# Moving the gate computation and the gated output weights, output bias and residual bias out of the prologue and into the attention pass

A Trainium2 kernel in raw Bass, reviewed for correctness before it was run.

## The reference

~~~python
import numpy as np
import jax
import jax.numpy as jnp
def _softmax(x, axis=-1):
    return jax.nn.softmax(x, axis=axis)
def _gelu(x):
    return jax.nn.gelu(x, approximate=True)
def _silu(x):
    return jax.nn.silu(x)
def _sigmoid(x):
    return jax.nn.sigmoid(x)
def _layernorm(x, axis=-1, eps=1e-05):
    m = jnp.mean(x, axis=axis, keepdims=True)
    v = jnp.var(x, axis=axis, keepdims=True)
    return (x - m) / jnp.sqrt(v + eps)
def _scatter_add(tgt, idx, src, axis=0):
    return tgt.at[idx].add(src)
def _segment_sum(src, seg, n):
    return jax.ops.segment_sum(src, seg, n)
kernel_name = 'mk_adaln_d1_jaxref_r8_dc63f4'
def setup_inputs(seed: int=0):
    np.random.seed(seed)
    _w = jnp.asarray
    def _L0_attn_setup():
        import jax, jax.numpy as jnp
        import numpy as np
        EMBED_DIM = 128
        NUM_HEADS = 16
        HEAD_DIM = EMBED_DIM // NUM_HEADS
        def apply_rope(x):
            B, T, H, D = x.shape
            half = D // 2
            theta = 10000.0 ** (-jnp.arange(half, dtype=x.dtype) / half)
            freqs = jnp.arange(T, dtype=x.dtype)[:, None] * theta[None, :]
            cos = freqs.reshape(1, T, 1, half)
            sin = jnp.sin(freqs).reshape(1, T, 1, half)
            cos = jnp.cos(freqs).reshape(1, T, 1, half)
            x1, x2 = (x[..., :half], x[..., half:])
            return jnp.concatenate([x1 * cos - x2 * sin, x1 * sin + x2 * cos], axis=-1)
        key = jax.random.key(seed)
        ks = jax.random.split(key, 9)
        s = 1.0 / np.sqrt(EMBED_DIM)
        inp = {'x': jax.random.normal(ks[0], (4, 256, EMBED_DIM), dtype=jnp.float32), 'Wq': jax.random.uniform(ks[1], (EMBED_DIM, EMBED_DIM), jnp.float32, -s, s), 'bq': jnp.zeros((EMBED_DIM,), jnp.float32), 'Wk': jax.random.uniform(ks[2], (EMBED_DIM, EMBED_DIM), jnp.float32, -s, s), 'bk': jnp.zeros((EMBED_DIM,), jnp.float32), 'Wv': jax.random.uniform(ks[3], (EMBED_DIM, EMBED_DIM), jnp.float32, -s, s), 'bv': jnp.zeros((EMBED_DIM,), jnp.float32), 'Wo': jax.random.uniform(ks[4], (EMBED_DIM, EMBED_DIM), jnp.float32, -s, s), 'bo': jnp.zeros((EMBED_DIM,), jnp.float32)}
        return inp
    _L0_attn_in = _L0_attn_setup()
    def _L0_ffn_setup():
        import jax, jax.numpy as jnp
        import numpy as np
        E = 16
        K = 4
        B, S, H, I = (4, 128, 128, 256)
        key = jax.random.key(seed)
        k0, k1, k2, k3 = jax.random.split(key, 4)
        scale = 0.02
        return {'hidden_states': jax.random.normal(k0, (B, S, H), jnp.float32), 'router_w': jax.random.normal(k1, (H, E), jnp.float32) * scale, 'router_b': jnp.zeros((E,), jnp.float32), 'w1': jax.random.normal(k2, (E, H, I), jnp.float32) * scale, 'b1': jnp.zeros((E, I), jnp.float32), 'w2': jax.random.normal(k3, (E, I, H), jnp.float32) * scale, 'b2': jnp.zeros((E, H), jnp.float32)}
    _L0_ffn_in = _L0_ffn_setup()
    _L0_c = _w((lambda *s: np.random.randn(*s).astype(np.float32) * 0.05)(2, 128))
    _L0_wmod = _w((lambda *s: np.random.randn(*s).astype(np.float32) * 0.05)(128, 6 * 128) * 128 ** (-0.5))
    _d = {'L0_attn_x': _L0_attn_in['x'], 'L0_attn_Wq': _L0_attn_in['Wq'], 'L0_attn_bq': _L0_attn_in['bq'], 'L0_attn_Wk': _L0_attn_in['Wk'], 'L0_attn_bk': _L0_attn_in['bk'], 'L0_attn_Wv': _L0_attn_in['Wv'], 'L0_attn_bv': _L0_attn_in['bv'], 'L0_attn_Wo': _L0_attn_in['Wo'], 'L0_attn_bo': _L0_attn_in['bo'], 'L0_ffn_router_w': _L0_ffn_in['router_w'], 'L0_ffn_router_b': _L0_ffn_in['router_b'], 'L0_ffn_w1': _L0_ffn_in['w1'], 'L0_ffn_b1': _L0_ffn_in['b1'], 'L0_ffn_w2': _L0_ffn_in['w2'], 'L0_ffn_b2': _L0_ffn_in['b2'], 'L0_c': _L0_c, 'L0_wmod': _L0_wmod}
    _x0 = _d['L0_attn_x']
    _d['L0_attn_x'] = jax.random.normal(jax.random.fold_in(jax.random.key(seed), 1), (2, 1024, 128), dtype=_x0.dtype)
    del _x0
    return _d
def reference(L0_attn_x, L0_attn_Wq, L0_attn_bq, L0_attn_Wk, L0_attn_bk, L0_attn_Wv, L0_attn_bv, L0_attn_Wo, L0_attn_bo, L0_ffn_router_w, L0_ffn_router_b, L0_ffn_w1, L0_ffn_b1, L0_ffn_w2, L0_ffn_b2, L0_c, L0_wmod):
    def _L0_attn_ref(x, Wq, bq, Wk, bk, Wv, bv, Wo, bo):
        import jax, jax.numpy as jnp
        import numpy as np
        EMBED_DIM = 128
        NUM_HEADS = 16
        HEAD_DIM = EMBED_DIM // NUM_HEADS
        def apply_rope(x):
            B, T, H, D = x.shape
            half = D // 2
            theta = 10000.0 ** (-jnp.arange(half, dtype=x.dtype) / half)
            freqs = jnp.arange(T, dtype=x.dtype)[:, None] * theta[None, :]
            cos = freqs.reshape(1, T, 1, half)
            sin = jnp.sin(freqs).reshape(1, T, 1, half)
            cos = jnp.cos(freqs).reshape(1, T, 1, half)
            x1, x2 = (x[..., :half], x[..., half:])
            return jnp.concatenate([x1 * cos - x2 * sin, x1 * sin + x2 * cos], axis=-1)
        B, T, C = x.shape
        H, D = (NUM_HEADS, HEAD_DIM)
        q = (x @ Wq.T + bq).reshape(B, T, H, D)
        k = (x @ Wk.T + bk).reshape(B, T, H, D)
        v = (x @ Wv.T + bv).reshape(B, T, H, D)
        q = apply_rope(q)
        k = apply_rope(k)
        scores = jnp.einsum('bthd,bshd->bhts', q, k) / np.sqrt(D).astype(x.dtype)
        attn = jax.nn.softmax(scores, axis=-1)
        out = jnp.einsum('bhts,bshd->bthd', attn, v).reshape(B, T, C)
        return out @ Wo.T + bo
    def _L0_ffn_ref(hidden_states, router_w, router_b, w1, b1, w2, b2):
        import jax, jax.numpy as jnp
        import numpy as np
        E = 16
        K = 4
        B, S, H, I = (4, 128, 128, 256)
        b, s, h = hidden_states.shape
        logits = hidden_states @ router_w + router_b
        probs = jax.nn.softmax(logits, axis=-1)
        topw, topi = jax.lax.top_k(probs, K)
        topw = topw / jnp.sum(topw, axis=-1, keepdims=True)
        combine = jnp.sum(jax.nn.one_hot(topi, E, dtype=hidden_states.dtype) * topw[..., None], axis=2)
        x = hidden_states.reshape(b * s, h)
        c = combine.reshape(b * s, E)
        def body(acc, expert):
            w1e, b1e, w2e, b2e, ce = expert
            hmid = jax.nn.gelu(x @ w1e + b1e, approximate=False)
            return (acc + (hmid @ w2e + b2e) * ce[:, None], None)
        out, _ = jax.lax.scan(body, jnp.zeros_like(x), (w1, b1, w2, b2, c.T))
        return out.reshape(b, s, h)
    x = L0_attn_x
    mod = (_silu(L0_c) @ L0_wmod).reshape(L0_c.shape[0], 6, 1, -1)
    sa, ca, ga, sb, cb, gb = (mod[:, 0], mod[:, 1], mod[:, 2], mod[:, 3], mod[:, 4], mod[:, 5])
    ga = (2 * (ga >= 0) - 1) * jnp.maximum(jnp.abs(ga), 0.25)
    gb = (2 * (gb >= 0) - 1) * jnp.maximum(jnp.abs(gb), 0.25)
    h = _layernorm(x, axis=-1) * (1 + ca) + sa
    x = x + ga * _L0_attn_ref(h, L0_attn_Wq, L0_attn_bq, L0_attn_Wk, L0_attn_bk, L0_attn_Wv, L0_attn_bv, L0_attn_Wo, L0_attn_bo)
    h = _layernorm(x, axis=-1) * (1 + cb) + sb
    x = x + gb * _L0_ffn_ref(h, L0_ffn_router_w, L0_ffn_router_b, L0_ffn_w1, L0_ffn_b1, L0_ffn_w2, L0_ffn_b2)
    return x
_drawn_inputs = setup_inputs
def setup_inputs(seed=0):
    import zlib
    import numpy as np
    out = dict(_drawn_inputs(seed))
    spreads = {'L0_attn_bq': (0.0, 0.8),
     'L0_attn_bk': (0.0, 0.8),
     'L0_attn_bv': (0.0, 0.59),
     'L0_attn_bo': (0.0, 0.322),
     'L0_ffn_router_b': (0.0, 0.8),
     'L0_ffn_b1': (0.0, 0.8),
     'L0_ffn_b2': (0.0, 0.631)}
    factors = {'L0_attn_Wq': 8.0,
     'L0_attn_Wk': 8.0,
     'L0_attn_Wv': 8.0,
     'L0_attn_Wo': 4.116,
     'L0_ffn_router_w': 4.826,
     'L0_ffn_w1': 8.0,
     'L0_ffn_w2': 8.0}
    for name, (base, spread) in spreads.items():
        noise = np.random.default_rng([zlib.crc32(name.encode()), seed]).standard_normal(out[name].shape)
        drawn = base * np.exp(spread * noise) if base else spread * noise
        out[name] = jnp.asarray(drawn.astype(out[name].dtype))
    for name, factor in factors.items():
        out[name] = (out[name] * factor).astype(out[name].dtype)
    return out
~~~

## The kernel before

This version passed the check below.

Parts that the change does not touch are left out, as marked.

~~~python
from contextlib import ExitStack
import concourse.bass as bass
from concourse import mybir
F32 = mybir.dt.float32
F32R = mybir.dt.float32r
BF16 = mybir.dt.bfloat16
ALU = mybir.AluOpType
ACT = mybir.ActivationFunctionType
AX = mybir.AxisListType
P = 128
B, T, C = 2, 1024, 128
H, D = 16, 8
E, I = 16, 256
TOPK = 4
TB = 512
NBLK = B * T // TB
NT = B * T // P
BT = TB // P
HG = 4
NG = H // HG
KT = T // P
NSTEP = NBLK * NG
VW = 32
TERMS = 6
ROWS = D * TERMS
SHIFT = 64
NSHIFT = 2
UNITS = KT * HG
MAXU = HG * BT
RING = 8
NBUF = 3
Q_ROWS = (slice(0, 5, 2), slice(1, 4, 2), slice(5, 6))
K_ROWS = (slice(3, 6), slice(0, 2), slice(2, 3))
ICH = I // P
EPS = 1e-5
LOOPS = (NSTEP - 4) // NBUF
MAX_PLAN = (2, 2, 2, 2, 2, 2, 2, 2)
SHIFT_AT = (3, 5, 6)
MAX_FROM = tuple(sum(MAX_PLAN[:k]) for k in range(KT + 1))
def block_program(nc: bass.Bass, x, wqkT, bqk, wvT, bv, woT, bo, router_w, router_b, w1, b1T, w2, b2,
                  cT, wmod, cos, sin, ident, identb, select, out):
    ctx = ExitStack()
    with ctx:
        def sb(name, shape, dt=F32):
            return ctx.enter_context(nc.sbuf_tensor(name, shape, dt))
        passing = ExitStack()
        projecting = ExitStack()
        def sbp(name, shape, dt=F32):
            return projecting.enter_context(nc.sbuf_tensor(name, shape, dt))
        def sba(name, shape, dt=F32):
            return passing.enter_context(nc.sbuf_tensor(name, shape, dt))
        def psum(name, shape, dt=F32):
            return ctx.enter_context(nc.psum_tensor(name, shape, dt))
        def sem(name):
            return ctx.enter_context(nc.semaphore(name))
        q_rows = nc.dram_tensor("q_rows", [NBLK, H * D, TERMS, TB], BF16, kind="Internal").ap()
        k_rows = nc.dram_tensor("k_rows", [B, H * D, TERMS, T], BF16, kind="Internal").ap()
# ... lines 58 to 64 left out
        bv_sb = sb("bv_sb", [P, C])
        wo_sb = sb("wo_sb", [P, C])
        wo_g = sb("wo_g", [P, B, C])
        bo_sb = sb("bo_sb", [P, C])
        bo_g = sb("bo_g", [P, B, C])
        cT_sb = sb("cT_sb", [P, B])
        silu_e = sb("silu_e", [P, B])
# ... lines 72 to 77 left out
        mod = sb("mod", [P, 6, B])
        raw_a = sb("raw_a", [P, B, C])
        sgn = sb("sgn", [P, B, C])
        mag = sb("mag", [P, B, C])
        ga_b = sb("ga_b", [P, B, C])
        gsgn = sb("gsgn", [P, B])
        gmag = sb("gmag", [P, B])
# ... lines 85 to 146 left out
        yT = sb("yT", [P, 2, TB])
        bank_s = [psum(f"bank_s{i}", [P, TB]) for i in range(2)]
        bank_m = [psum(f"bank_m{i}", [P, 2 * TB]) for i in range(2)]
        bank_o = psum("bank_o", [P, TB])
        bank_x = psum("bank_x", [P, TB])
        shift_psum = bank_x[:, :].bitcast(BF16)[SHIFT:SHIFT + NSHIFT, 0:TB]
        bank_w = [bank_m[0][:, 0:TB], bank_m[0][:, TB:2 * TB], bank_m[1][:, 0:TB], bank_x[:, :]]
        bank_e = [bank_s[0][:, :], bank_s[1][:, :]]
        bank_e_last = bank_e + [bank_m[1][:, TB:2 * TB]]
        bank_y = [bank_s[0][:, :], bank_s[1][:, :], bank_o[:, :], bank_x[:, :]]
        bank_h = [bank_m[0][:, 0:TB], bank_m[0][:, TB:2 * TB]]
        bank_c = [bank_m[1][:, 0:TB], bank_m[1][:, TB:2 * TB]]
        bank_r = bank_h
        in_mod = sem("in_mod")
        in_proj = sem("in_proj")
        in_consts = sem("in_consts")
        in_x = [sem(f"in_x{b}") for b in range(B)]
        in_rope = sem("in_rope")
# ... lines 165 to 171 left out
        silu_wide = sem("silu_wide")
        mod_mm = sem("mod_mm")
        mod_ok = sem("mod_ok")
        gate_ok = sem("gate_ok")
        ln_stat = sem("ln_stat")
        ln_mv = sem("ln_mv")
# ... lines 178 to 247 left out
        N_MOD = 12
        GROUPS = (range(0, NBLK - 1), range(NBLK - 1, NBLK))
        TOP_BASE = (0, 2 * (NBLK - 1) * BT + 8, 2 * NBLK * BT + 16)
        N_MODIN, N_PROJ, N_CONST, N_LATE = 2, 5, 5, 5
        N_ZEROED = 3 * NBUF + 2
        REGULAR = [(p, n) for p in range(2) for n in range(NBLK)]
        BEGINNING = [(0, n) for n in range(NBLK - 1)] + [(1, n) for n in range(NBLK - 2)] \
# ... lines 255 to 259 left out
        N_STORES = 3 * (1 + 2)
# ... lines 261 to 287 left out
        def cut_weights(pool, e, p, nth, used):
            pool.wait_ge(w_in[p], nth * 32)
            wait(pool, y_mm, used)
            pool.tensor_tensor(bias[p][:, :], b1_sb[:, bass.ds(e * ICH, ICH)], ones_w[:, 0:ICH],
                               ALU.mult).then_inc(bias_ok, 1)
            for w in range(2):
                pool.tensor_tensor(w_hi[p][:, w, :], w_st[p][:, w, :],
                                   ones_w[:, 0:1].broadcast_to([P, I]), ALU.mult).then_inc(w_hi_ok, 1)
                pool.wait_ge(w_hi_ok, e * 2 + (w + 1))
                pool.tensor_tensor(w_lo[p][:, w, :], w_st[p][:, w, :], w_hi[p][:, w, :].bitcast(F32),
# ... lines 298 to 300 left out
        def _(sp):
# ... lines 302 to 312 left out
            sp.dma_start(x_sb[:, KT:2 * KT, :], x_t[:, KT:2 * KT, :]).then_inc(in_x[1], 16)
            sp.dma_start(id_b[:, :], identb).then_inc(in_consts, 16)
            sp.dma_start(wo_sb[:, :], woT).then_inc(in_consts, 16)
            sp.dma_start(bo_sb[:, :], bo.partition_broadcast(P)).then_inc(in_consts, 16)
            sp.dma_start(rw_sb[:, :], router_w).then_inc(in_consts, 16)
            sp.dma_start(rb_sb[:, :], router_b.partition_broadcast(P)).then_inc(in_consts, 16)
            sp.wait_ge(zeroed, N_ZEROED)
            for p in range(NBUF):
# ... lines 321 to 348 left out
            load_weights(sp, 1, 1)
            with sp.Fori(1, E // 2) as pair:
                for p in range(2):
                    load_weights(sp, pair * 2 + p, p)
            o_t = out.rearrange("b (n p) c -> p (b n) c", p=P)
            for n in range(NBLK):
                sp.wait_ge(out_ok, n + 1)
                sp.dma_start(o_t[:, n * BT:(n + 1) * BT, :], x1[:, n * BT:(n + 1) * BT, :]).then_inc(stored, 16)
            sp.wait_ge(stored, 16 * NBLK)
        @block.gpsimd
        def _(pool):
            pool.memset(neg_half[:, :], -0.5).then_inc(const_ok, 1)
            pool.memset(ones_w[:, :], 1.0).then_inc(const_ok, 1)
            pool.memset(zrow[:, :], 0.0).then_inc(zeroed, 1)
            pool.memset(ones_row[:, :], 1.0).then_inc(zeroed, 1)
            pool.memset(Ks[0][:, :, :].bitcast(F32), 0.0).then_inc(zeroed, 1)
            pool.memset(Qs[0][:, :, :].bitcast(F32), 0.0).then_inc(zeroed, 1)
            pool.wait_ge(const_ok, 2)
            for b in range(B):
                pool.wait_ge(ln_eps, b + 1)
                r = slice(b * KT, (b + 1) * KT)
                pool.tensor_tensor(rstd[:, r], veps[:, r], neg_half[:, r], ALU.pow).then_inc(ln_rstd, 1)
            for p in range(1, NBUF):
                pool.memset(Ks[p][:, :, :].bitcast(F32), 0.0).then_inc(zeroed, 1)
                pool.memset(Qs[p][:, :, :].bitcast(F32), 0.0).then_inc(zeroed, 1)
            for p in range(NBUF):
                pool.memset(Vs[p][:, :, :, :], 0.0).then_inc(zeroed, 1)
            pool.wait_ge(zeroed, N_ZEROED)
            for p in range(NBUF):
                pool.memset(Vs[p][:, :, :, D:D + 1], 1.0).then_inc(vones_ok, 1)
            pool.wait_ge(vones_ok, NBUF)
            def cut(n, w):
                k = 2 * n + w
                part = (q_part, k_part)[w]
                pool.wait_ge(part_hi, k + 1)
                wait(pool, part_mid, k - 1)
                wait(pool, part_lo, k - 1)
                pool.tensor_tensor(rest[:, w, :], roped[:, w, :], part[:, 0, n, :], ALU.subtract).then_inc(part_rest, 1)
                pool.wait_ge(part_rest, k + 1)
                pool.wait_ge(part_mid, k + 1)
                pool.tensor_tensor(part[:, 2, n, :], rest[:, w, :], part[:, 1, n, :], ALU.subtract).then_inc(part_lo, 1)
            for n in range(NBLK):
                for w in range(2):
                    cut(n, w)
            pool.wait_ge(mod_ok, N_MOD)
            pool.wait_ge(in_consts, 16 * N_CONST)
            for b in range(B):
                pool.tensor_tensor(wo_g[:, b, :], wo_sb[:, :], ga_b[:, b, :], ALU.mult).then_inc(gate_ok, 1)
                pool.tensor_tensor(bo_g[:, b, :], bo_sb[:, :], ga_b[:, b, :], ALU.mult).then_inc(gate_ok, 1)
            def stage_v(b, m, p):
                wait(pool, pv_mm, (m - NBUF + 1) * KT)
                pool.tensor_copy(Vs[p][:, :, :, 0:D],
                                 v_all[:, b * KT:(b + 1) * KT, bass.ds((m & (NG - 1)) * (HG * D), HG * D)]
                                 .rearrange("p k (h d) -> p k h d", h=HG)).then_inc(v_staged, 1)
            for b in range(B):
                pool.wait_ge(v_ok, 2 * (b + 1))
                if b == 0:
                    pool.wait_ge(gate_ok, 2 * B)
                    for c in range(B):
                        r = slice(c * KT, (c + 1) * KT)
                        pool.tensor_tensor(x_sb[:, r, :], x_sb[:, r, :],
                                           bo_g[:, c, :].unsqueeze(1).broadcast_to([P, KT, C]), ALU.add).then_inc(xbias_ok, 1)
                by_steps(pool, b * 2 * NG, 2 * NG, lambda m, p, b=b: stage_v(b, m, p))
            pool.wait_ge(in_late, 16 * N_LATE)
            cut_weights(pool, 0, 0, 1, 0)
            cut_weights(pool, 1, 1, 1, 0)
            for gi, blocks in enumerate(GROUPS):
                pool.wait_ge(eps2, gi + 1)
                r = slice(blocks[0] * BT, (blocks[-1] + 1) * BT)
                pool.tensor_tensor(rstd[:, r], veps[:, r], neg_half[:, r], ALU.pow).then_inc(rstd2, 1)
            for p in range(2):
                cut_weights(pool, 2 + p, p, 2, BEGINNING.index((p, NBLK - 1)) + 1)
            with pool.Fori(2, E // 2) as pair:
                for p in range(2):
                    cut_weights(pool, pair * 2 + p, p, pair + 1, (pair * 2 + p - 1) * NBLK)
        @block.scalar
        def _(act):
            act.wait_ge(in_mod, 16 * N_MODIN)
            act.activation(silu_e[:, :], cT_sb[:, :], ACT.Exp, scale=-1.0).then_inc(silu_exp, 1)
            def modulate_h(n):
                b = n // 2
                act.wait_ge(xT_mm, n + 1)
                act.activation(hT[:, n * TB:(n + 1) * TB], bank_o[:, :], ACT.Identity,
                               bias=mod[:, 0, b:b + 1], scale=mod[:, 1, b:b + 1]).then_inc(hT_ok, 1)
            def first_parts(n):
                for w in range(2):
                    part = (q_part, k_part)[w]
                    act.wait_ge(rope_sum, 2 * n + w + 1)
                    act.copy(part[:, 0, n, :], roped[:, w, :]).then_inc(part_hi, 1)
                for w in range(2):
                    part = (q_part, k_part)[w]
                    act.wait_ge(part_rest, 2 * n + w + 1)
                    act.copy(part[:, 1, n, :], rest[:, w, :]).then_inc(part_mid, 1)
            act.wait_ge(mod_ok, 3)
            modulate_h(0)
            modulate_h(1)
            first_parts(0)
            modulate_h(2)
            modulate_h(3)
            for n in (1, 2, 3):
                first_parts(n)
# ... lines 450 to 520 left out
                if k == 0:
                    modulate_h2(NBLK - 1)
                if k == 1:
                    route_exp(1)
                if k == 3:
                    take_weights(NBLK - 1)
            with act.Fori(1, E // 2) as i:
                for k, (p, n) in enumerate(REGULAR):
                    expert_step(i * 2 + p, i * 2 * NBLK + k, k, p, n)
            for n in range(NBLK):
                act.wait_ge(y_mm, E * NBLK)
                wait(act, y_tr, n - 1)
                act.activation(yT[:, n % 2, :], bank_y[n], ACT.Copy, scale=gb_c[:, n // 2:n // 2 + 1]).then_inc(yT_ok, 1)
        @block.vector
        def _(dve):
            dve.memset(ext[:, :, :], -1.0).then_inc(ext_init, 1)
            dve.memset(combT[:, :], 0.0).then_inc(pad_init, 1)
            dve.memset(b2_parts[:, :, :], 0.0).then_inc(pad_init, 1)
            def statistics(b):
                dve.wait_ge(in_x[b], 16)
                for t in range(b * KT, (b + 1) * KT):
                    dve.bn_stats(stats[:, t, :], x_sb[:, t, :]).then_inc(ln_stat, 1)
                dve.wait_ge(ln_stat, (b + 1) * KT)
                for t in range(b * KT, (b + 1) * KT):
                    dve.bn_aggr(mv[:, t, :], stats[:, t, :]).then_inc(ln_mv, 1)
                dve.wait_ge(ln_mv, (b + 1) * KT)
                r = slice(b * KT, (b + 1) * KT)
                dve.tensor_scalar(veps[:, r], mv[:, r, 1], EPS, None, ALU.add).then_inc(ln_eps, 1)
            statistics(0)
            dve.wait_ge(silu_exp, 1)
            dve.tensor_scalar(silu_d[:, :], silu_e[:, :], 1.0, None, ALU.add).then_inc(silu_step, 1)
            dve.wait_ge(silu_step, 1)
            dve.reciprocal(silu_r[:, :], silu_d[:, :]).then_inc(silu_step, 1)
            dve.wait_ge(silu_step, 2)
            dve.tensor_tensor(silu_c[:, :], silu_r[:, :], cT_sb[:, :], ALU.mult).then_inc(silu_step, 1)
            dve.wait_ge(silu_step, 3)
            dve.wait_ge(const_ok, 2)
            for b in range(B):
                dve.tensor_scalar(silu_w[:, b, :], ones_w[:, :], silu_c[:, b:b + 1], None, ALU.mult).then_inc(silu_wide, 1)
            dve.wait_ge(mod_mm, 1)
            dve.tensor_copy(mod[:, :, :], bank_s[0][:, 0:6 * B].rearrange("p (j b) -> p j b", b=B)).then_inc(mod_ok, 1)
            dve.wait_ge(mod_ok, 1)
            for j in (1, 4):
                dve.tensor_scalar(mod[:, j, :], mod[:, j, :], 1.0, None, ALU.add).then_inc(mod_ok, 1)
            def gates():
                dve.wait_ge(mod_mm, 2)
                dve.tensor_copy(raw_a[:, :, :], bank_s[1][:, 0:B * C].rearrange("p (b c) -> p b c", b=B)).then_inc(mod_ok, 1)
                dve.wait_ge(mod_ok, 4)
                for base, raw, s2, mg, gate in ((4, raw_a[:, :, :], sgn[:, :, :], mag[:, :, :], ga_b[:, :, :]),
                                                (8, mod[:, 5, :], gsgn[:, :], gmag[:, :], gb_c[:, :])):
                    dve.tensor_scalar(s2, raw, 0.0, 2.0, ALU.is_ge, ALU.mult).then_inc(mod_ok, 1)
                    dve.scalar_tensor_tensor(out=mg, in0=raw, scalar=-1.0, in1=raw, op0=ALU.mult, op1=ALU.max).then_inc(mod_ok, 1)
                    dve.wait_ge(mod_ok, base + 2)
                    dve.tensor_scalar(mg, mg, 0.25, None, ALU.max).then_inc(mod_ok, 1)
                    dve.wait_ge(mod_ok, base + 3)
                    dve.scalar_tensor_tensor(out=gate, in0=s2, scalar=-1.0, in1=mg, op0=ALU.add, op1=ALU.mult).then_inc(mod_ok, 1)
            def normalise(b):
                dve.wait_ge(ln_rstd, b + 1)
                for t in range(b * KT, (b + 1) * KT):
                    dve.tensor_scalar(xn[:, t, :], x_sb[:, t, :], mv[:, t, 0:1], rstd[:, t:t + 1],
                                      ALU.subtract, ALU.mult).then_inc(ln_done, 1)
            def rope(n):
                half = slice((n % 2) * TB, (n % 2 + 1) * TB)
                for w in range(2):
                    k = 2 * n + w
                    wait(dve, rope_sum, k - 1)
                    dve.wait_ge(qk_mm, 2 * k + 1)
                    dve.scalar_tensor_tensor(out=rope_a[:, w, :], in0=bank_m[w][:, 0:TB], scalar=bqk_sb[:, 2 * w:2 * w + 1],
                                             in1=cos_sb[:, half], op0=ALU.add, op1=ALU.mult).then_inc(rope_half, 1)
                    dve.wait_ge(qk_mm, 2 * k + 2)
                    dve.scalar_tensor_tensor(out=rope_b[:, w, :], in0=bank_m[w][:, TB:2 * TB],
                                             scalar=bqk_sb[:, 2 * w + 1:2 * w + 2],
                                             in1=sin_sb[:, half], op0=ALU.add, op1=ALU.mult).then_inc(rope_half, 1)
                    dve.wait_ge(rope_half, 2 * k + 2)
                    wait(dve, part_hi, k - 1)
                    wait(dve, part_rest, k - 1)
                    dve.tensor_tensor(roped[:, w, :], rope_a[:, w, :], rope_b[:, w, :], ALU.add).then_inc(rope_sum, 1)
            def value_bias(n):
                dve.wait_ge(v_mm, n + 1)
                dve.tensor_tensor(v_all[:, n * BT:(n + 1) * BT, :], bank_x[:, :].rearrange("p (t c) -> p t c", t=BT),
                                  bv_sb[:, :].unsqueeze(1).broadcast_to([P, BT, C]), ALU.add).then_inc(v_ok, 1)
            statistics(1)
            normalise(0)
            normalise(1)
            dve.wait_ge(in_proj, 16 * N_PROJ)
            dve.wait_ge(in_rope, 32)
            rope(0)
            rope(1)
            value_bias(0)
            value_bias(1)
            rope(2)
            rope(3)
            value_bias(2)
            value_bias(3)
            gates()
            def maxima(m, q, r):
                dve.wait_ge(max_mm, m * MAXU + r + 1)
                wait(dve, shift_lo, (m - NBUF) * HG + r // BT + 1)
                dve.tensor_reduce(neg_max[q][:, r:r + 1], bank_m[r % 2][:, :], AX.X, ALU.max,
                                  negate=True).then_inc(max_ok, 1)
                if r % BT == BT - 1:
                    hh = r // BT
                    cols = slice(hh * BT, (hh + 1) * BT)
                    dve.wait_ge(max_ok, m * MAXU + r + 1)
                    wait(dve, shift_tr, (m - NBUF) * HG + hh + 1)
                    dve.tensor_copy(shift_parts[q][:, cols, 0], neg_max[q][:, cols]).then_inc(shift_hi, 1)
                    dve.wait_ge(shift_hi, m * HG + hh + 1)
                    dve.tensor_tensor(shift_parts[q][:, cols, 1], neg_max[q][:, cols], shift_parts[q][:, cols, 0],
                                      ALU.subtract).then_inc(shift_lo, 1)
            def divide(n, where):
                dve.wait_ge(o_tr, n + 1)
                wait(dve, attn_ok, n)
                o4 = bank_x[:, :].rearrange("p (t h w) -> p t h w", t=BT, h=HG)
                dve.reciprocal(rden[:, :].rearrange("p (t h) -> p t h", t=BT), o4[:, :, :, D]).then_inc(rden_ok, 1)
                dve.wait_ge(rden_ok, n + 1)
                dve.tensor_tensor(where, o4[:, :, :, 0:D],
                                  rden[:, :].rearrange("p (t h) -> p t h", t=BT).unsqueeze(3).broadcast_to([P, BT, HG, D]),
                                  ALU.mult).then_inc(attn_ok, 1)
            attn_g = attn[:, :, :].rearrange("p (n t) c -> p n t c", n=NBLK)
            def attn_at(n):
                return attn_g[:, bass.ds((n & (NSTEP - NG)) >> 2, 1), :, bass.ds((n & (NG - 1)) * (HG * D), HG * D)]\
                    .rearrange("p n t (h d) -> p (n t) h d", h=HG)
            def dve_step(n, p, first):
                for r in range(MAXU):
                    maxima(n + 1, (p + 1) % NBUF, r)
                    if r == 4 and not first:
                        divide(n - 1, attn_at(n - 1))
            def residual(gi):
                tiles = range(GROUPS[gi][0] * BT, (GROUPS[gi][-1] + 1) * BT)
                for n in GROUPS[gi]:
                    dve.wait_ge(wo_mm, n + 1)
                    dve.wait_ge(xbias_ok, B)
                    b = slice(n * BT, (n + 1) * BT)
                    dve.tensor_tensor(x1[:, b, :], bank_w[n].rearrange("p (t c) -> p t c", t=BT), x_sb[:, b, :],
                                      ALU.add).then_inc(x1_ok, 1)
                for n in GROUPS[gi]:
                    dve.wait_ge(x1_ok, n + 1)
                    for t in range(n * BT, (n + 1) * BT):
                        dve.bn_stats(stats[:, t, :], x1[:, t, :]).then_inc(st2, 1)
# ... lines 660 to 665 left out
            def normalise2(gi):
                dve.wait_ge(rstd2, gi + 1)
                for t in range(GROUPS[gi][0] * BT, (GROUPS[gi][-1] + 1) * BT):
                    dve.tensor_scalar(xn[:, t, :], x1[:, t, :], mv[:, t, 0:1], rstd[:, t:t + 1],
                                      ALU.subtract, ALU.mult).then_inc(xn2, 1)
            def low_half(n):
                dve.wait_ge(h2hi_ok, n + 1)
                cols = slice(n * TB, (n + 1) * TB)
                dve.tensor_tensor(h2_lo[:, cols], h2f[:, n, :], h2_hi[:, cols].bitcast(F32), ALU.subtract).then_inc(h2lo_ok, 1)
            def route(gi):
# ... lines 676 to 678 left out
                for n in GROUPS[gi]:
                    b = slice(n * BT, (n + 1) * BT)
                    dve.wait_ge(route_mm, n + 1)
                    dve.wait_ge(in_consts, 16 * N_CONST)
                    dve.tensor_tensor(logit[:, b, :], bank_w[n][:, 0:BT * E].rearrange("p (t e) -> p t e", t=BT),
                                      rb_sb[:, :].unsqueeze(1).broadcast_to([P, BT, E]), ALU.add).then_inc(logit_ok, 1)
                dve.wait_ge(logit_ok, GROUPS[gi][-1] + 1)
                dve.tensor_reduce(neg_lmax[:, r], logit[:, r, :], AX.X, ALU.max, negate=True).then_inc(lmax_ok, 1)
                dve.wait_ge(lmax_ok, 2 * gi + 1)
                dve.tensor_tensor(shifted[:, r, :], logit[:, r, :],
                                  neg_lmax[:, r].unsqueeze(2).broadcast_to([P, count, E]), ALU.add).then_inc(lmax_ok, 1)
            def choose(gi):
                tiles = range(GROUPS[gi][0] * BT, (GROUPS[gi][-1] + 1) * BT)
                count, r, base = len(tiles), slice(tiles[0], tiles[-1] + 1), TOP_BASE[gi]
                dve.wait_ge(rexp_ok, gi + 1)
                for t in tiles:
                    dve.max(top8[:, t, :], ext[:, t, :]).then_inc(top_ok, 1)
                dve.wait_ge(top_ok, base + count)
                dve.memset(top8[:, r, TOPK:8], -1.0).then_inc(top_ok, 1)
                dve.wait_ge(top_ok, base + count + 1)
                for t in tiles:
                    dve.match_replace(marked[:, t, :], top8[:, t, :], ext[:, t, :], -2.0).then_inc(top_ok, 1)
            def weigh(gi):
                tiles = range(GROUPS[gi][0] * BT, (GROUPS[gi][-1] + 1) * BT)
                count, r, base = len(tiles), slice(tiles[0], tiles[-1] + 1), TOP_BASE[gi]
                dve.wait_ge(top_ok, base + 2 * count + 1)
                dve.scalar_tensor_tensor(out=chosen[:, r, :], in0=marked[:, r, 0:E], scalar=-2.0, in1=ext[:, r, 0:E],
                                         op0=ALU.is_equal, op1=ALU.mult).then_inc(top_ok, 1)
                dve.wait_ge(top_ok, base + 2 * count + 2)
                dve.tensor_reduce(csum[:, r], chosen[:, r, :], AX.X, ALU.add).then_inc(top_ok, 1)
                dve.wait_ge(top_ok, base + 2 * count + 3)
                dve.reciprocal(crec[:, r], csum[:, r]).then_inc(top_ok, 1)
                dve.wait_ge(top_ok, base + 2 * count + 4)
                dve.tensor_tensor(comb[:, r, :], chosen[:, r, :], crec[:, r].unsqueeze(2).broadcast_to([P, count, E]),
                                  ALU.mult).then_inc(comb_ok, 1)
                dve.wait_ge(comb_ok, gi + 1)
                dve.tensor_copy(comb_parts[:, r, 0, :], comb[:, r, :]).then_inc(top_ok, 1)
                dve.wait_ge(top_ok, base + 2 * count + 5)
                dve.tensor_tensor(comb_r[:, r, :], comb[:, r, :], comb_parts[:, r, 0, :], ALU.subtract).then_inc(top_ok, 1)
                dve.wait_ge(top_ok, base + 2 * count + 6)
                dve.tensor_copy(comb_parts[:, r, 1, :], comb_r[:, r, :]).then_inc(top_ok, 1)
                dve.wait_ge(top_ok, base + 2 * count + 7)
                dve.tensor_tensor(comb_parts[:, r, 2, :], comb_r[:, r, :], comb_parts[:, r, 1, :], ALU.subtract).then_inc(top_ok, 1)
            for r in range(MAXU):
                maxima(0, 0, r)
            dve_step(0, 0, True)
            dve_step(1, 1, False)
            with dve.Fori(0, LOOPS) as i:
                for k in range(2, 2 + NBUF):
                    dve_step(i * NBUF + k, k % NBUF, False)
            dve_step(NSTEP - 2, (NSTEP - 2) % NBUF, False)
            divide(NSTEP - 2, attn_at(NSTEP - 2))
            dve.wait_ge(in_late, 16 * N_LATE)
            dve.wait_ge(pad_init, 2)
            rows = slice(0, 3 * E)
            dve.tensor_copy(b2_parts[rows, 0, :], b2_sb[rows, :]).then_inc(b2_step, 1)
            dve.wait_ge(b2_step, 1)
            dve.tensor_tensor(b2_r[rows, :], b2_sb[rows, :], b2_parts[rows, 0, :], ALU.subtract).then_inc(b2_step, 1)
            dve.wait_ge(b2_step, 2)
            dve.tensor_copy(b2_parts[rows, 1, :], b2_r[rows, :]).then_inc(b2_step, 1)
            dve.wait_ge(b2_step, 3)
            dve.tensor_tensor(b2_parts[rows, 2, :], b2_r[rows, :], b2_parts[rows, 1, :], ALU.subtract).then_inc(b2_step, 1)
            for n in GROUPS[0]:
                dve.wait_ge(a_tr, n + 1)
                dve.tensor_copy(attnT[:, n, :], bank_w[n]).then_inc(aT_ok, 1)
            residual(0)
            normalise2(0)
            for n in GROUPS[0]:
                b = n // 2
                dve.wait_ge(x2_tr, n + 1)
                dve.tensor_scalar(h2f[:, n, :], bank_w[n], mod[:, 4, b:b + 1], mod[:, 3, b:b + 1],
                                  ALU.mult, ALU.add).then_inc(h2_ok, 1)
            for n in GROUPS[0]:
                dve.wait_ge(h2_ok, n + 1)
                dve.tensor_copy(h2_hi[:, n * TB:(n + 1) * TB], h2f[:, n, :]).then_inc(h2hi_ok, 1)
            for n in GROUPS[0]:
                low_half(n)
            route(0)
            choose(0)
            divide(NSTEP - 1, attn_at(NSTEP - 1))
            weigh(0)
            residual(1)
            def expert_step(s, k):
                q = k % 2
                for c in range(ICH):
                    dve.wait_ge(gelu_ok, s * ICH + c + 1)
                    if c == 0:
                        dve.wait_ge(cb_mm, s + 1)
                    wait(dve, glo_ok, (s - 2) * ICH + c + 1)
                    dve.tensor_tensor(gc_sb[:, q, c, :], g_sb[:, q, c, :], bank_c[q], ALU.mult).then_inc(gc_ok, 1)
                for c in range(ICH):
                    dve.wait_ge(ghi_ok, s * ICH + c + 1)
# ... lines 771 to 793 left out
        def _(pe):
            pe.wait_ge(in_mod, 16 * N_MODIN)
            pe.wait_ge(silu_step, 3)
            for j in range(6):
                mm = pe.matmul(bank_s[0][:, j * B:(j + 1) * B], wmod_sb[:, j, :], silu_c[:, :], start=True, stop=True)
            mm.then_inc(mod_mm, 1)
            pe.wait_ge(silu_wide, B)
            for b in range(B):
                mm = pe.matmul(bank_s[1][:, b * C:(b + 1) * C], silu_w[:, b, :], wmod_sb[:, 2, :], start=True, stop=True)
            mm.then_inc(mod_mm, 1)
            def transpose_x(n):
                pe.wait_ge(ln_done, (n + 1) * BT)
# ... lines 806 to 880 left out
            def out_product(n):
                pe.wait_ge(gate_ok, 2 * B)
                pe.wait_ge(aT_ok, n + 1)
                for t in range(BT):
                    mm = pe.matmul(bank_w[n][:, t * C:(t + 1) * C], attnT[:, n, t * P:(t + 1) * P], wo_g[:, n // 2, :],
                                   start=True, stop=True)
                mm.then_inc(wo_mm, 1)
# ... lines 888 to 906 left out
                for kt in range(KT):
                    units = [] if last else list(range(MAX_FROM[kt], MAX_FROM[kt + 1]))
                    scores(n, p, kt, 0, last)
                    scores(n, p, kt, 1, last)
                    if kt == 0 and not last:
                        pe.wait_ge(staged[q], (turn + 1) * 48)
                    if len(units) > 1:
                        max_unit(m, q, units.pop(0))
                    if kt == 0 and not first:
                        turn_shift(n, p, HG - 1)
                    scores(n, p, kt, 2, last)
                    if last:
                        scores(n, p, kt, 3, last)
                    if kt > 0:
                        products(n, p, kt - 1)
                    elif not first:
                        products(n - 1, (p - 1) % NBUF, KT - 1)
                    if len(units) > 1:
                        max_unit(m, q, units.pop(0))
                    if not last:
                        scores(n, p, kt, 3, last)
                    for r in units:
                        max_unit(m, q, r)
                    if kt == 1 and not first:
                        turn_sums(n - 1)
                    if kt in SHIFT_AT and not last:
                        if kt == SHIFT_AT[0]:
                            wait(pe, attn_ok, n)
                        turn_shift(m, q, SHIFT_AT.index(kt))
                    if last and kt == 0:
                        for b in GROUPS[0]:
                            turn_attention(b)
                    if last and kt == 1:
                        for b in GROUPS[0]:
                            out_product(b)
                    if last and kt == 7:
                        for b in GROUPS[0]:
                            router(b)
                    if last and kt == 5:
                        for b in GROUPS[0]:
                            turn_normalised(b)
            pe.wait_ge(rope_half, 4 * NBLK)
            pe.wait_ge(v_ok, NBLK)
            pe.wait_ge(hT_ok, NBLK)
            pe.wait_ge(mod_ok, N_MOD)
            pe.wait_ge(in_consts, 16 * N_CONST)
            pe.wait_ge(staged[0], 48)
            for r in range(MAXU):
                max_unit(0, 0, r)
                if r % BT == BT - 1 and r > BT:
                    turn_shift(0, 0, r // BT - 1)
            turn_shift(0, 0, HG - 1)
            pe_step(0, 0, 0, True, False)
            pe_step(1, 1, 0, False, False)
            with pe.Fori(0, LOOPS) as i:
                for k in range(2, 2 + NBUF):
                    pe_step(i * NBUF + k, k % NBUF, i + (k + 1) // NBUF, False, False)
            pe_step(NSTEP - 2, (NSTEP - 2) % NBUF, (NSTEP - 1) // NBUF, False, False)
            pe_step(NSTEP - 1, (NSTEP - 1) % NBUF, None, False, True)
            products(NSTEP - 1, (NSTEP - 1) % NBUF, KT - 1)
            turn_sums(NSTEP - 1)
            pe.wait_ge(attn_ok, NSTEP)
            turn_attention(NBLK - 1)
            out_product(NBLK - 1)
            for n in GROUPS[0]:
                turn_weights(n)
            def add_bias(n):
                pe.wait_ge(combT_ok, n + 1)
                for i in range(3):
                    pe.matmul(bank_y[n], b2_parts[:, i, :], combT[:, n * TB:(n + 1) * TB], start=False, stop=False,
                              skip_group_check=True)
            def expert_hidden(e, s, k, p, n):
                q = k % 2
                cols = slice(n * TB, (n + 1) * TB)
                if n == 0:
                    pe.wait_ge(w_lo_ok, e * 2 + 1)
                wait(pe, gc_ok, (s - 1) * ICH)
                pe.matmul(bank_c[q], select_sb[:, bass.ds(e, 1), :].rearrange("k e m -> k (e m)"), combT[:, cols],
                          start=True, stop=True).then_inc(cb_mm, 1)
                for c in range(ICH):
                    part = slice(c * P, (c + 1) * P)
                    wait(pe, gelu_ok, (s - 1) * ICH + c + 1)
                    pe.matmul(bank_h[c], w_hi[p][:, 0, part], h2_hi[:, cols], start=True, stop=False)
                    pe.matmul(bank_h[c], w_hi[p][:, 0, part], h2_lo[:, cols], start=False, stop=False)
                    pe.matmul(bank_h[c], w_lo[p][:, 0, part], h2_hi[:, cols], start=False, stop=True).then_inc(h_mm, 1)
            def expert_sum(e, s, k, p, n, begin=False):
                q = k % 2
                if n == 0:
                    pe.wait_ge(w_lo_ok, e * 2 + 2)
# ... lines 996 to 1003 left out
            LAST = 2 * NBLK - 1
# ... lines 1005 to 1036 left out
def kernel(L0_attn_x, L0_attn_Wq, L0_attn_bq, L0_attn_Wk, L0_attn_bk, L0_attn_Wv, L0_attn_bv, L0_attn_Wo, L0_attn_bo,
# ... lines 1038 to 1045 left out
    cos = np.tile(np.cos(angle).T, (2 * H, 1)).astype(f32)
    sin = np.tile(np.concatenate([-np.sin(angle).T, np.sin(angle).T]), (H, 1)).astype(f32)
# ... lines 1048 to 1077 left out
    for name, a in arrays.items():
        a = np.ascontiguousarray(a)
        feeds[f"in_{name}"] = a
        args.append(nc.dram_tensor(f"in_{name}", a.shape, mybir.dt.from_np(a.dtype), kind="ExternalInput").ap())
    args.append(nc.dram_tensor("out_dram", (B, T, C), F32, kind="ExternalOutput").ap())
# ... lines 1083 to 1086 left out
~~~

## The change

The gate values `ga_b` and `gb_c`, and the products `wo_g`, `bo_g` and `x_sb + bo_g`, are first needed after attention, so they should not hold up its start. VectorE now only copies the raw gate out of `bank_s[1]` in the prologue and runs the rest of `gates()` after the second attention step. GpSimd stages the first batch's values straight away and builds the gated weights and the biased residual before it stages the second batch. TensorE then waits only until both modulation results have left PSUM (`mod_ok` at 4) before it starts on scores.

~~~diff
--- before.py
+++ after.py
@@ -389,21 +389,21 @@
                 pool.tensor_tensor(part[:, 2, n, :], rest[:, w, :], part[:, 1, n, :], ALU.subtract).then_inc(part_lo, 1)
             for n in range(NBLK):
                 for w in range(2):
                     cut(n, w)
-            pool.wait_ge(mod_ok, N_MOD)
-            pool.wait_ge(in_consts, 16 * N_CONST)
-            for b in range(B):
-                pool.tensor_tensor(wo_g[:, b, :], wo_sb[:, :], ga_b[:, b, :], ALU.mult).then_inc(gate_ok, 1)
-                pool.tensor_tensor(bo_g[:, b, :], bo_sb[:, :], ga_b[:, b, :], ALU.mult).then_inc(gate_ok, 1)
             def stage_v(b, m, p):
                 wait(pool, pv_mm, (m - NBUF + 1) * KT)
                 pool.tensor_copy(Vs[p][:, :, :, 0:D],
                                  v_all[:, b * KT:(b + 1) * KT, bass.ds((m & (NG - 1)) * (HG * D), HG * D)]
                                  .rearrange("p k (h d) -> p k h d", h=HG)).then_inc(v_staged, 1)
             for b in range(B):
                 pool.wait_ge(v_ok, 2 * (b + 1))
-                if b == 0:
+                if b == 1:
+                    pool.wait_ge(mod_ok, N_MOD)
+                    pool.wait_ge(in_consts, 16 * N_CONST)
+                    for b in range(B):
+                        pool.tensor_tensor(wo_g[:, b, :], wo_sb[:, :], ga_b[:, b, :], ALU.mult).then_inc(gate_ok, 1)
+                        pool.tensor_tensor(bo_g[:, b, :], bo_sb[:, :], ga_b[:, b, :], ALU.mult).then_inc(gate_ok, 1)
                     pool.wait_ge(gate_ok, 2 * B)
                     for c in range(B):
                         r = slice(c * KT, (c + 1) * KT)
                         pool.tensor_tensor(x_sb[:, r, :], x_sb[:, r, :],
@@ -561,11 +561,11 @@
             dve.tensor_copy(mod[:, :, :], bank_s[0][:, 0:6 * B].rearrange("p (j b) -> p j b", b=B)).then_inc(mod_ok, 1)
             dve.wait_ge(mod_ok, 1)
             for j in (1, 4):
                 dve.tensor_scalar(mod[:, j, :], mod[:, j, :], 1.0, None, ALU.add).then_inc(mod_ok, 1)
+            dve.wait_ge(mod_mm, 2)
+            dve.tensor_copy(raw_a[:, :, :], bank_s[1][:, 0:B * C].rearrange("p (b c) -> p b c", b=B)).then_inc(mod_ok, 1)
             def gates():
-                dve.wait_ge(mod_mm, 2)
-                dve.tensor_copy(raw_a[:, :, :], bank_s[1][:, 0:B * C].rearrange("p (b c) -> p b c", b=B)).then_inc(mod_ok, 1)
                 dve.wait_ge(mod_ok, 4)
                 for base, raw, s2, mg, gate in ((4, raw_a[:, :, :], sgn[:, :, :], mag[:, :, :], ga_b[:, :, :]),
                                                 (8, mod[:, 5, :], gsgn[:, :], gmag[:, :], gb_c[:, :])):
                     dve.tensor_scalar(s2, raw, 0.0, 2.0, ALU.is_ge, ALU.mult).then_inc(mod_ok, 1)
@@ -611,9 +611,8 @@
             rope(2)
             rope(3)
             value_bias(2)
             value_bias(3)
-            gates()
             def maxima(m, q, r):
                 dve.wait_ge(max_mm, m * MAXU + r + 1)
                 wait(dve, shift_lo, (m - NBUF) * HG + r // BT + 1)
                 dve.tensor_reduce(neg_max[q][:, r:r + 1], bank_m[r % 2][:, :], AX.X, ALU.max,
@@ -722,8 +721,9 @@
             for r in range(MAXU):
                 maxima(0, 0, r)
             dve_step(0, 0, True)
             dve_step(1, 1, False)
+            gates()
             with dve.Fori(0, LOOPS) as i:
                 for k in range(2, 2 + NBUF):
                     dve_step(i * NBUF + k, k % NBUF, False)
             dve_step(NSTEP - 2, (NSTEP - 2) % NBUF, False)
@@ -947,9 +947,9 @@
                             turn_normalised(b)
             pe.wait_ge(rope_half, 4 * NBLK)
             pe.wait_ge(v_ok, NBLK)
             pe.wait_ge(hT_ok, NBLK)
-            pe.wait_ge(mod_ok, N_MOD)
+            pe.wait_ge(mod_ok, 4)
             pe.wait_ge(in_consts, 16 * N_CONST)
             pe.wait_ge(staged[0], 48)
             for r in range(MAXU):
                 max_unit(0, 0, r)
~~~

## The check

The check is the build for the chip, then a run in the instruction-level simulator with its race detector on. The run must end, and the outputs must be finite and agree with the reference within bounds. The ways it can end:

A. it passes
B. a data race: two accesses to the same memory (SBUF, PSUM or DRAM) that nothing orders, a PSUM bank conflict among them
C. a semaphore race: a wait that different increments can meet, or an increment or clear that is not ordered with a wait and can change what the wait sees
D. deadlock or hang: instructions wait on each other for ever, whether the build finds the cycle, the simulator stops, or the run times out
E. NaN or inf turns up in an output or on the way
F. wrong values: finite, but they differ from the reference by more than the check allows
G. a read of memory that was never written or still holds another tile's data, or an access out of bounds
H. the build refuses the kernel: no space, an operand or instruction that the hardware rules do not allow, or a check of the builder such as low-precision accumulation
I. the chip stops the program with an error

## The review, before the run

**PSUM banks `bank_s[0]` and `bank_s[1]` (highest risk).** TensorE writes the modulation products there and later overwrites both banks with scores. The old wait was `mod_ok` at 12; the new one is `pe.wait_ge(mod_ok, 4)`.
- VectorE increments in order: 1 is the `mod` copy out of `bank_s[0]`, 2 and 3 are the two in-place `+1.0` ops, and 4 is the `raw_a` copy out of `bank_s[1]`.
- Both PSUM reads are therefore complete at 4, and the rest of `gates()` reads only SBUF.
- VectorE is the only engine that increments `mod_ok`, so no other increment can satisfy the wait. `act.wait_ge(mod_ok, 3)` stays valid when the count runs on to 4.

**Other protection the old wait gave.** The other prologue banks have their own waits:
- `bank_m` is covered by `rope_half` at 16.
- `bank_x` is covered by `v_ok` at 4.
- `bank_o` is covered by `hT_ok` at 4.

**Early `dve.wait_ge(mod_mm, 2)`.** TensorE reaches the second `mod_mm` after `silu_wide` at 2. VectorE issues both of those increments before it waits on `mod_mm` at all. There is no cycle, and TensorE does this before `transpose_x`.

**Counts inside `gates()`.** The start value is 4. The first pass gives 5 and 6, waits for 6, gives 7, waits for 7, gives 8. The second pass, with base 8, ends at 12, which is `N_MOD`. The wait for 4 before `raw_a` is read is kept.

**Deadlock through GpSimd.** GpSimd waits for `mod_ok` at 12 only at `b == 1`, after staging m = 0..7.
- VectorE reaches `gates()` after its step 1, which needs the maxima for step 2 and the division of step 0.
- TensorE needs at most the first few staged V tiles for that. Staging for m = 0, 1, 2 does not wait on `pv_mm`.
- Staging m = 7 needs `pv_mm` at 5 × 8 = 40. That depends on VectorE passing `gates()`, but `gates()` waits on nothing from GpSimd.
- `in_consts` at 80 comes from five early DMAs that precede `sp.wait_ge(zeroed, N_ZEROED)`.
- GpSimd then goes on to m = 8. TensorE may stall on `v_staged` meanwhile, but nothing GpSimd waits for needs step 8.

**Shadowed `b`.** The inner `for b in range(B)` reuses the outer name. It leaves `b` at B − 1 = 1, which is already the outer value in that branch. So `by_steps(pool, b * 2 * NG, ...)` and the `b=b` default still get 1. This is fragile and would break for a different branch or a larger B, but it is correct here.

**`x_sb` in-place add.** The earlier readers are `statistics` and `normalise` on VectorE, both ahead of `value_bias`. GpSimd now has `v_ok` at 4 and `mod_ok` at 12 before it writes. The later reader, `residual`, waits for `xbias_ok` at B. The add still follows normalisation, so the layernorm input is unchanged.

**`wo_g` and `bo_g`.** `out_product` waits for `gate_ok` at 4. It first runs in step 15, after GpSimd has passed the start of `b == 1`. GpSimd's own read of `bo_g` follows `pool.wait_ge(gate_ok, 2 * B)`.

**`gb_c` on ScalarE.** The chain is the VectorE write, `mod_ok` 12, GpSimd, `gate_ok` 4, TensorE `out_product`, then `y_mm`, which ScalarE waits for. It is ordered without the old TensorE wait.

**Lifetime.** `raw_a`, `sgn`, `mag`, `ga_b`, `gsgn`, `gmag`, `wo_g` and `bo_g` come from `sb`, not from the `passing` or `projecting` stacks. Using them later does not meet reused memory. The allocation of `gb_c` is not shown, but it was already live until the end of the kernel.

**Staging without the old gate wait.** `stage_v` for batch 0 reads `v_all` after `v_ok` at 2. The `Vs` memsets precede it through `vones_ok`. It relied on nothing in `gates()`.

**Numerics and shapes.** The operations and operands are the same; only the order changes.

**Least trust.** The lowered `pe.wait_ge(mod_ok, 4)` deserves the least trust, with the shadowed `b` next. Both close with numbers.

Chances: A 92%, B 3%, C 1%, D 2%, E 0.3%, F 1%, G 0.4%, H 0.2%, I 0.1%.

Forecast: A.

## The result

The version passed the check.

## Which parts matter

Each of these was run through the same check:

- the change without its part at lines 393 to 397 (from `pool.wait_ge(mod_ok, N_MOD)`) of the kernel before: deadlocked ("DeadlockException: Deadlock detected! / simulate(): machine quiescent with 53 timeline(s) still parked — deadlock: /   core 0 I-2093: parked on SemWait { wait: SyncWait { sync_type: semaphore, id: 138, ant_name: Some("max_mm"), wait_mode: sem_ge_imm, wait_value: Some(20), wait_reg: None }, receive_overhead_ns: 7 }")
- the change without its part at lines 405 to 405 (from `if b == 0:`) of the kernel before: deadlocked ("DeadlockException: Deadlock detected! / simulate(): machine quiescent with 57 timeline(s) still parked — deadlock: /   core 0 I-2081: parked on SemWait { wait: SyncWait { sync_type: semaphore, id: 138, ant_name: Some("max_mm"), wait_mode: sem_ge_imm, wait_value: Some(20), wait_reg: None }, receive_overhead_ns: 7 }")
- the change without its part at lines 565 to 567 (from `def gates():`) of the kernel before: deadlocked ("DeadlockException: Deadlock detected! / simulate(): machine quiescent with 29 timeline(s) still parked — deadlock: /   core 0 I-2031: parked on SemWait { wait: SyncWait { sync_type: semaphore, id: 138, ant_name: Some("max_mm"), wait_mode: sem_ge_imm, wait_value: Some(1), wait_reg: None }, receive_overhead_ns: 7 }")

## Why

The change moves `gates()` on VectorE behind `dve_step(1, 1, False)`. That is sound only if nothing VectorE needs before that point waits for `mod_ok` at 12. Three runs, each with one part left out, deadlocked in three different ways.

**GpSimd must stage the first values before it waits for the gates.**
- In the passing version GpSimd stages m = 0..7 and reaches `pool.wait_ge(mod_ok, N_MOD)` only under `if b == 1:`.
- The run that kept the old block above `stage_v` deadlocked on `max_mm` at 20. `maxima` waits for `m * MAXU + r + 1` and `MAXU` is 16, so 20 is m = 1, r = 3, in `dve_step(0, 0, True)`.
- On TensorE, step 0 at kt = 1 has units 2 and 3. Unit 2, the 19th, comes before `products(n, p, kt - 1)`. Unit 3, the 20th, comes after it.
- In code order, GpSimd's wait for 12 stands before any staging, TensorE's first products stand before the 20th unit, and VectorE's wait for 20 stands before `gates()`. So VectorE waits for TensorE, TensorE for staged values, GpSimd for `gates()`, and `gates()` is behind VectorE's own wait. The bodies of `products` and `max_unit` are left out, so TensorE's link is inferred; the value 20 fits it exactly.

**The gate block must not be lost.** The part at line 405 holds the five added lines below `if b == 1:` as well as that line, so the second run kept `if b == 0:` and had neither the old gate block nor the new one. Nothing printed then increments `gate_ok`, and `pool.wait_ge(gate_ok, 2 * B)` stands before the first staging; the run stopped at the same 20. The instruction ids agree: I-2081 is twelve below the I-2093 of the first run, which had both blocks of two waits and four multiplies. The new block under `if b == 0:` was not run. There the wait for 12 would stand before the first staging, and the inner `for b in range(B)` would leave `b` at 1, so that steps 8..15 would be staged first. In the passing version the shadowed `b` ends at 1, already the outer value.

**The `raw_a` copy must stay in the prologue.** It is the fourth increment of `mod_ok`, after the `mod` copy and two adds. With the copy left inside `gates()`, the run deadlocked on `max_mm` at 1. TensorE's `pe.wait_ge(mod_ok, 4)` stands before `max_unit(0, 0, r)`. VectorE's wait for 1 stands before `gates()`, where the fourth increment then lies.

**TensorE's wait at 4.** Both PSUM reads, `bank_s[0]` into `mod` and `bank_s[1]` into `raw_a`, carry an increment and are done at 4. The rest of `gates()` reads SBUF. A wait left at `N_MOD` should close the same cycle at the first unit, because the later increments are behind `maxima`; not run alone. A wait at 3 would no longer name the `raw_a` copy. The `rope_half` increments come later in VectorE's queue, and whether the race detector would accept them alone is not run.

**Later consumers.** `out_product` keeps `pe.wait_ge(gate_ok, 2 * B)`, and `residual` keeps `dve.wait_ge(xbias_ok, B)`. The in-place add to `x_sb` follows `v_ok` at 4, and `value_bias` follows `normalise` on VectorE. Inside `gates()` the counts still run from 4 to 12.

**Not settled.** No run isolates the two edits that move the `gates()` call or the edit of the TensorE wait. The helpers `wait` and `by_steps`, and several engine bodies, are left out. Nothing shown gives the time gained.

## On a chip

Speed is open: the moved GpSimd adds and multiplies can run beside VectorE's attention work, and the Trainium skill's SBUF page says a GpSimd instruction that reads SBUF and a VectorE instruction with two SBUF inputs lock each other out of the shared port. That affects time only; the PSUM hand-over rests on `mod_ok` increments attached to the copies themselves, as the code shows. No chip run is shown.

## The review in hindsight

The forecast was right. Two steps decided it. The first was the count "Both PSUM reads are therefore complete at 4", which the run that left the copy inside `gates()` confirms from the other side. The second was the deadlock trace: "GpSimd waits for `mod_ok` at 12 only at `b == 1`, after staging m = 0..7", together with "`gates()` waits on nothing from GpSimd". The run that put the wait back before staging deadlocked, so the pass depends on that placement.

One step was looser than it needed to be: "TensorE needs at most the first few staged V tiles for that." The lines printed allow an exact count. To issue all sixteen units of m = 2 in step 1, TensorE passes the products of step 0 and of step 1 up to kt = 6, so it needs the values of steps 0 and 1. Staging for those has no positive `pv_mm` target. The review also placed its least trust on the wait at 4 and the shadowed `b`, while one of the three runs turns on where GpSimd's `mod_ok` wait stands and another on the gate block being present at all.

## What to carry to other kernels

When a computation moves later on one engine, list every wait on the other engines for a count of its semaphore that needs the moved increments, and check in code order that none stands before work which the moving engine needs to reach the new place. The parts of such a move depend on each other: leaving out any one of the three that were run turned a pass into a deadlock. When a wait is lowered, name the instruction that makes the last increment it now counts, check that every access the old wait ordered is still ordered, and check that this instruction does not stand behind work that needs the waiter.
